# Layer-0 attention row maxima: mask bias moved from a PE accumulation into the Vector engine's max reduction

A Trainium2 kernel in raw Bass, reviewed for correctness before it was run.

## The reference

~~~python
import numpy as np
import jax
import jax.numpy as jnp
def _softmax(x, axis=-1):
    return jax.nn.softmax(x, axis=axis)
def _gelu(x):
    return jax.nn.gelu(x, approximate=True)
def _silu(x):
    return jax.nn.silu(x)
def _sigmoid(x):
    return jax.nn.sigmoid(x)
def _layernorm(x, axis=-1, eps=1e-05):
    m = jnp.mean(x, axis=axis, keepdims=True)
    v = jnp.var(x, axis=axis, keepdims=True)
    return (x - m) / jnp.sqrt(v + eps)
def _scatter_add(tgt, idx, src, axis=0):
    return tgt.at[idx].add(src)
def _segment_sum(src, seg, n):
    return jax.ops.segment_sum(src, seg, n)
kernel_name = 'mk_xattn_ffn_d2_seqx_r4_38396b'
def setup_inputs(seed: int=0):
    np.random.seed(seed)
    _w = jnp.asarray
    def _rec_inputs():
        import jax
        import jax.numpy as jnp
        _rk = jax.random.key(seed)
        x = -0.0002928 + 1 * jax.random.normal(jax.random.fold_in(_rk, 1), (64, 128, 256), jnp.float32)
        _lenS = 128 - jax.random.randint(jax.random.fold_in(_rk, 7), (64,), 0, max(1, 128 // 4) + 1, jnp.int32)
        _lenS2 = 128 - jax.random.randint(jax.random.fold_in(_rk, 8), (64,), 0, max(1, 128 // 4) + 1, jnp.int32)
        _ctx_1024P = jax.random.normal(jax.random.fold_in(_rk, 11), (64, 16, 256), jnp.float32)
        _ctx_1024c = jax.random.dirichlet(jax.random.fold_in(_rk, 511), 0.3 * jnp.ones((16,), jnp.float32), (64, 128))
        _ctx_1024t = jnp.einsum('bsk,bkd->bsd', _ctx_1024c, _ctx_1024P)
        _ctx_1024t = _ctx_1024t * jax.lax.rsqrt(jnp.mean(jnp.square(_ctx_1024t)) + 1e-12) * 0.953939
        ctx_1024 = -1.39393e-06 + 0.999914 * (_ctx_1024t + 0.3 * jax.random.normal(jax.random.fold_in(_rk, 611), (64, 128, 256), jnp.float32))
        _validS = jnp.arange(128)[None, :] < _lenS[:, None]
        _validS2 = jnp.arange(128)[None, :] < _lenS2[:, None]
        _causal = jnp.tril(jnp.ones((128, 128), dtype=bool))
        mask_Bx1xSxS2_if1 = jnp.where(jnp.ones((64, 1, 128, 128), dtype=bool), 1, 0).astype(jnp.int32)
        return (x, ctx_1024, _lenS2, mask_Bx1xSxS2_if1)
    x, ctx_1024, _lenS2, mask_Bx1xSxS2_if1 = _rec_inputs()
    def _L0_xattn_setup():
        import jax, jax.numpy as jnp
        import numpy as np
        D_MODEL = 256
        H = 16
        D_K = D_MODEL // H
        NEG_INF = -1000000000.0
        key = jax.random.key(seed)
        ks = jax.random.split(key, 12)
        B, S = (2, 512)
        scale = 1.0 / np.sqrt(D_MODEL)
        inp = {'q': jax.random.normal(ks[0], (B, S, D_MODEL), dtype=jnp.float32), 'k': jax.random.normal(ks[1], (B, S, D_MODEL), dtype=jnp.float32), 'v': jax.random.normal(ks[2], (B, S, D_MODEL), dtype=jnp.float32), 'mask': jnp.ones((B, 1, S, S), dtype=jnp.int32), 'w_q': jax.random.normal(ks[3], (D_MODEL, D_MODEL), dtype=jnp.float32) * scale, 'b_q': jnp.zeros((D_MODEL,), dtype=jnp.float32), 'w_k': jax.random.normal(ks[4], (D_MODEL, D_MODEL), dtype=jnp.float32) * scale, 'b_k': jnp.zeros((D_MODEL,), dtype=jnp.float32), 'w_v': jax.random.normal(ks[5], (D_MODEL, D_MODEL), dtype=jnp.float32) * scale, 'b_v': jnp.zeros((D_MODEL,), dtype=jnp.float32), 'w_o': jax.random.normal(ks[6], (D_MODEL, D_MODEL), dtype=jnp.float32) * scale, 'b_o': jnp.zeros((D_MODEL,), dtype=jnp.float32)}
        return inp
    _L0_xattn_all = _L0_xattn_setup()
    _L0_xattn_in = {k: v for k, v in _L0_xattn_all.items() if k in ('w_q', 'b_q', 'w_k', 'b_k', 'w_v', 'b_v', 'w_o', 'b_o')}
    del _L0_xattn_all
    def _L0_ffn_setup():
        import jax, jax.numpy as jnp
        import numpy as np
        EPS = 1e-05
        def _quantize(W):
            gamma = jnp.mean(jnp.abs(W))
            return jnp.clip(jnp.round(W / (gamma + EPS)), -1.0, 1.0)
        key = jax.random.key(seed)
        k_x, k_w1, k_b1, k_w2, k_b2 = jax.random.split(key, 5)
        n_embd = 256
        d_ff = 4 * n_embd
        B, S = (4, 1024)
        bound1 = 1.0 / np.sqrt(n_embd)
        bound2 = 1.0 / np.sqrt(d_ff)
        x = jax.random.normal(k_x, (B, S, n_embd), dtype=jnp.float32)
        W1 = jax.random.uniform(k_w1, (d_ff, n_embd), jnp.float32, -bound1, bound1)
        b1 = jax.random.uniform(k_b1, (d_ff,), jnp.float32, -bound1, bound1)
        W2 = jax.random.uniform(k_w2, (n_embd, d_ff), jnp.float32, -bound2, bound2)
        b2 = jax.random.uniform(k_b2, (n_embd,), jnp.float32, -bound2, bound2)
        return {'x': x, 'W1': W1, 'b1': b1, 'W2': W2, 'b2': b2}
    _L0_ffn_all = _L0_ffn_setup()
    _L0_ffn_in = {k: v for k, v in _L0_ffn_all.items() if k in ('W1', 'b1', 'W2', 'b2')}
    del _L0_ffn_all
    def _L1_xattn_setup():
        import jax, jax.numpy as jnp
        import numpy as np
        import math
        NEG = -1000000.0
        key = jax.random.key(seed)
        ks = jax.random.split(key, 8)
        B, S, D = (4, 512, 256)
        std = 1.0 / math.sqrt(D)
        return {'queries': jax.random.normal(ks[0], (B, S, D), jnp.float32), 'keys': jax.random.normal(ks[1], (B, S, D), jnp.float32), 'values': jax.random.normal(ks[2], (B, S, D), jnp.float32), 'valid_len': jax.random.randint(ks[3], (B,), 1, S, dtype=jnp.int64 if jax.config.jax_enable_x64 else jnp.int32), 'W_q': jax.random.normal(ks[4], (D, D), jnp.float32) * std, 'W_k': jax.random.normal(ks[5], (D, D), jnp.float32) * std, 'W_v': jax.random.normal(ks[6], (D, D), jnp.float32) * std, 'W_o': jax.random.normal(ks[7], (D, D), jnp.float32) * std}
    _L1_xattn_all = _L1_xattn_setup()
    _L1_xattn_in = {k: v for k, v in _L1_xattn_all.items() if k in ('W_q', 'W_k', 'W_v', 'W_o')}
    del _L1_xattn_all
    def _L1_ffn_setup():
        import jax, jax.numpy as jnp
        import numpy as np
        E = 8
        D = 256
        DO = 256
        R = 64
        H = 64
        B, T = (8, 512)
        key = jax.random.key(seed)
        ks = jax.random.split(key, 12)
        s = lambda k, shape, fan: jax.random.normal(k, shape, jnp.float32) / np.sqrt(fan)
        return {'x': jax.random.normal(ks[0], (B, T, D), jnp.float32), 'W_base': s(ks[1], (D, DO), D), 'b_base': jnp.zeros((DO,), jnp.float32), 'Wd1': s(ks[2], (E, D, H), D), 'bd1': jnp.zeros((E, H), jnp.float32), 'Wd2': s(ks[3], (E, H, D), H), 'bd2': jnp.zeros((E, D), jnp.float32), 'Wa_down': s(ks[4], (E, D, R), D), 'ba_down': jnp.zeros((E, R), jnp.float32), 'Wa_up': s(ks[5], (E, R, DO), R), 'ba_up': jnp.zeros((E, DO), jnp.float32)}
    _L1_ffn_all = _L1_ffn_setup()
    _L1_ffn_in = {k: v for k, v in _L1_ffn_all.items() if k in ('W_base', 'b_base', 'Wd1', 'bd1', 'Wd2', 'bd2', 'Wa_down', 'ba_down', 'Wa_up', 'ba_up')}
    del _L1_ffn_all
    return {'x': x, 'ctx_1024': ctx_1024, '_lenS2': _lenS2, 'mask_Bx1xSxS2_if1': mask_Bx1xSxS2_if1, 'L0_xattn_w_q': _L0_xattn_in['w_q'], 'L0_xattn_b_q': _L0_xattn_in['b_q'], 'L0_xattn_w_k': _L0_xattn_in['w_k'], 'L0_xattn_b_k': _L0_xattn_in['b_k'], 'L0_xattn_w_v': _L0_xattn_in['w_v'], 'L0_xattn_b_v': _L0_xattn_in['b_v'], 'L0_xattn_w_o': _L0_xattn_in['w_o'], 'L0_xattn_b_o': _L0_xattn_in['b_o'], 'L0_ffn_W1': _L0_ffn_in['W1'], 'L0_ffn_b1': _L0_ffn_in['b1'], 'L0_ffn_W2': _L0_ffn_in['W2'], 'L0_ffn_b2': _L0_ffn_in['b2'], 'L1_xattn_W_q': _L1_xattn_in['W_q'], 'L1_xattn_W_k': _L1_xattn_in['W_k'], 'L1_xattn_W_v': _L1_xattn_in['W_v'], 'L1_xattn_W_o': _L1_xattn_in['W_o'], 'L1_ffn_W_base': _L1_ffn_in['W_base'], 'L1_ffn_b_base': _L1_ffn_in['b_base'], 'L1_ffn_Wd1': _L1_ffn_in['Wd1'], 'L1_ffn_bd1': _L1_ffn_in['bd1'], 'L1_ffn_Wd2': _L1_ffn_in['Wd2'], 'L1_ffn_bd2': _L1_ffn_in['bd2'], 'L1_ffn_Wa_down': _L1_ffn_in['Wa_down'], 'L1_ffn_ba_down': _L1_ffn_in['ba_down'], 'L1_ffn_Wa_up': _L1_ffn_in['Wa_up'], 'L1_ffn_ba_up': _L1_ffn_in['ba_up']}
def reference(x, ctx_1024, _lenS2, mask_Bx1xSxS2_if1, L0_xattn_w_q, L0_xattn_b_q, L0_xattn_w_k, L0_xattn_b_k, L0_xattn_w_v, L0_xattn_b_v, L0_xattn_w_o, L0_xattn_b_o, L0_ffn_W1, L0_ffn_b1, L0_ffn_W2, L0_ffn_b2, L1_xattn_W_q, L1_xattn_W_k, L1_xattn_W_v, L1_xattn_W_o, L1_ffn_W_base, L1_ffn_b_base, L1_ffn_Wd1, L1_ffn_bd1, L1_ffn_Wd2, L1_ffn_bd2, L1_ffn_Wa_down, L1_ffn_ba_down, L1_ffn_Wa_up, L1_ffn_ba_up):
    import jax
    import jax.numpy as jnp
    def _L0_xattn_ref(q, k, v, mask, w_q, b_q, w_k, b_k, w_v, b_v, w_o, b_o):
        import jax, jax.numpy as jnp
        import numpy as np
        D_MODEL = 256
        H = 16
        D_K = D_MODEL // H
        NEG_INF = -1000000000.0
        B, S, _ = q.shape
        query = q @ w_q + b_q
        key_p = k @ w_k + b_k
        value = v @ w_v + b_v
        def split(x):
            return x.reshape(B, S, H, D_K).transpose(0, 2, 1, 3)
        query, key_p, value = (split(query), split(key_p), split(value))
        scores = jnp.einsum('bhqd,bhkd->bhqk', query, key_p) / jnp.sqrt(jnp.asarray(D_K, dtype=query.dtype))
        scores = jnp.where(mask == 0, NEG_INF, scores)
        attn = jax.nn.softmax(scores, axis=-1)
        out = jnp.einsum('bhqk,bhkd->bhqd', attn, value)
        out = out.transpose(0, 2, 1, 3).reshape(B, S, H * D_K)
        return out @ w_o + b_o
    def _L0_ffn_ref(x, W1, b1, W2, b2):
        import jax, jax.numpy as jnp
        import numpy as np
        EPS = 1e-05
        def _quantize(W):
            gamma = jnp.mean(jnp.abs(W))
            return jnp.clip(jnp.round(W / (gamma + EPS)), -1.0, 1.0)
        Wq1 = _quantize(W1)
        Wq2 = _quantize(W2)
        h = jax.nn.relu(jnp.einsum('bsd,fd->bsf', x, Wq1) + b1)
        out = jnp.einsum('bsf,df->bsd', h, Wq2) + b2
        return out
    def _L1_xattn_ref(queries, keys, values, valid_len, W_q, W_k, W_v, W_o):
        import jax, jax.numpy as jnp
        import numpy as np
        import math
        NEG = -1000000.0
        NUM_HEADS = 16
        B, S, D = queries.shape
        hd = D // NUM_HEADS
        def split_heads(x):
            return x.reshape(B, -1, NUM_HEADS, hd).transpose(0, 2, 1, 3)
        q = split_heads(queries @ W_q.T)
        k = split_heads(keys @ W_k.T)
        v = split_heads(values @ W_v.T)
        scale = 1.0 / math.sqrt(hd)
        scores = jnp.einsum('bhqd,bhkd->bhqk', q, k) * scale
        kpos = jnp.arange(scores.shape[-1])
        pad_mask = kpos[None, None, None, :] >= valid_len[:, None, None, None]
        scores = jnp.where(pad_mask, NEG, scores)
        attn = jax.nn.softmax(scores, axis=-1)
        out = jnp.einsum('bhqk,bhkd->bhqd', attn, v)
        out = out.transpose(0, 2, 1, 3).reshape(B, -1, D)
        return out @ W_o.T
    def _L1_ffn_ref(x, W_base, b_base, Wd1, bd1, Wd2, bd2, Wa_down, ba_down, Wa_up, ba_up):
        import jax, jax.numpy as jnp
        import numpy as np
        E = 8
        D = 256
        DO = 256
        R = 64
        H = 64
        B, T = (8, 512)
        base = jnp.einsum('btd,do->bto', x, W_base) + b_base
        h = jax.nn.relu(jnp.einsum('btd,edh->ebth', x, Wd1) + bd1[:, None, None, :])
        recon = jnp.einsum('ebth,ehd->ebtd', h, Wd2) + bd2[:, None, None, :]
        losses = jnp.mean((recon - x[None]) ** 2, axis=(2, 3))
        idx = jnp.argmin(losses, axis=0)
        a = jax.nn.relu(jnp.einsum('btd,bdr->btr', x, Wa_down[idx]) + ba_down[idx][:, None, :])
        adapter_out = jnp.einsum('btr,bro->bto', a, Wa_up[idx]) + ba_up[idx][:, None, :]
        return base + adapter_out
    x = x + _L0_xattn_ref(_layernorm(x, axis=-1), ctx_1024, ctx_1024, mask_Bx1xSxS2_if1, L0_xattn_w_q, L0_xattn_b_q, L0_xattn_w_k, L0_xattn_b_k, L0_xattn_w_v, L0_xattn_b_v, L0_xattn_w_o, L0_xattn_b_o)
    x = x + _L0_ffn_ref(_layernorm(x, axis=-1), L0_ffn_W1, L0_ffn_b1, L0_ffn_W2, L0_ffn_b2)
    x = x + _L1_xattn_ref(_layernorm(x, axis=-1), ctx_1024, ctx_1024, _lenS2, L1_xattn_W_q, L1_xattn_W_k, L1_xattn_W_v, L1_xattn_W_o)
    x = x + _L1_ffn_ref(_layernorm(x, axis=-1), L1_ffn_W_base, L1_ffn_b_base, L1_ffn_Wd1, L1_ffn_bd1, L1_ffn_Wd2, L1_ffn_bd2, L1_ffn_Wa_down, L1_ffn_ba_down, L1_ffn_Wa_up, L1_ffn_ba_up)
    return x
_drawn_inputs = setup_inputs
def setup_inputs(seed=0):
    import zlib
    import numpy as np
    out = dict(_drawn_inputs(seed))
    spreads = {'L0_xattn_b_q': (0.0, 0.423),
     'L0_xattn_b_k': (0.0, 2.0),
     'L0_xattn_b_v': (0.0, 0.1),
     'L0_xattn_b_o': (0.0, 0.1),
     'L1_ffn_b_base': (0.0, 2.0),
     'L1_ffn_bd1': (0.0, 0.8),
     'L1_ffn_bd2': (0.0, 0.8),
     'L1_ffn_ba_down': (0.0, 2.0),
     'L1_ffn_ba_up': (0.0, 2.0)}
    factors = {'L0_ffn_b1': 8.0,
     'L0_ffn_b2': 183.411,
     'L1_xattn_W_q': 8.0,
     'L1_xattn_W_k': 8.0,
     'L1_xattn_W_v': 8.0,
     'L1_xattn_W_o': 8.0,
     'L1_ffn_W_base': 8.0,
     'L1_ffn_Wd1': 8.0,
     'L1_ffn_Wd2': 8.0,
     'L1_ffn_Wa_down': 8.0,
     'L1_ffn_Wa_up': 8.0}
    for name, (base, spread) in spreads.items():
        noise = np.random.default_rng([zlib.crc32(name.encode()), seed]).standard_normal(out[name].shape)
        drawn = base * np.exp(spread * noise) if base else spread * noise
        out[name] = jnp.asarray(drawn.astype(out[name].dtype))
    for name, factor in factors.items():
        out[name] = (out[name] * factor).astype(out[name].dtype)
    return out
~~~

## The kernel before

This version passed the check below.

Parts that the change does not touch are left out, as marked.

~~~python
from contextlib import ExitStack
import numpy as np
import concourse.bass as bass
from concourse import mybir
F32 = mybir.dt.float32
F16 = mybir.dt.float16
BF16 = mybir.dt.bfloat16
I32 = mybir.dt.int32
U32 = mybir.dt.uint32
ALU = mybir.AluOpType
ACT = mybir.ActivationFunctionType
AX = mybir.AxisListType
RADD = bass.bass_isa.ReduceOp.add
P = 128
B = 64
D = 256
KD = D // P
H = 16
HD = D // H
F = 1024
KF = F // P
E = 8
R = 64
PB = 2
NP = B // PB
T = PB * P
AW = KD * R + D + 1
QUADS = 4 * PB
UNITS = 2 * PB
PAIRS = H // 2
UH = H // 2
ROWS = 4 * HD + 3
MASK_ROW = 4 * HD
EPS = 1e-5
ROUND = 1.5 * 2.0 ** 23
SCALE = 0.25
NEG = -1e30
BIG16 = 65504.0
M_DOWN = 2.0 ** -15
M_UP = -32768.0
NX = 6
NC = 4
NR = 3
XN = (1, 0, 1, 0)
BODY = 16
FIRST = -20
END = BODY * (NP - 1) + 84
DENSE = ("T2", "mT11", "rec2", "rec3", "O0", "rec4", "rec5", "q1", "rec6", "rec7", "v0", "T1", "mT00", "F1_0", "loss",
         "F1_1", "k0", "F1_2", "k1", "mT01", "F1_3", "T0", "O1", "down", "cnt", "q0", "up", "mT10", "T3", "F2",
         "hd0", "hd1", "v1", "rec0", "rec1")
def at(t, o):
    p, rest = divmod(t - o, BODY)
    return (p,) if rest == 0 and 0 <= p < NP else ()
def ring(l, p):
    return (2 * p + 5 * l) % NR
class Signal:
    def __init__(self, sem, per=1):
        self.sem, self.per, self.known = sem, per, {}
    def done(self, eng, p, n=None):
        if p < 0:
            return
        value = p * self.per + (self.per if n is None else n + 1)
        if self.known.get(eng, 0) < value:
            self.known[eng] = value
            eng.wait_ge(self.sem, value)
def build(nc, x, lens, mask, mask_t, wq0, bq0, wk0, bk0, wv0, bv0, wo0, bo0, w1t, b1, w2t, b2,
          wq1, wk1, wv1, wo1, w_base, wd1, bd1, wd2, bd2, adapters, ctx_in, out):
    with ExitStack() as ctx:
        def sb(name, shape, dt):
            return ctx.enter_context(nc.sbuf_tensor(name, shape, dt))
        def pb(name):
            return ctx.enter_context(nc.psum_tensor(name, [P, 512], F32))
        def sem(name):
            return ctx.enter_context(nc.semaphore(name))
        def signal(name, per=1):
            return Signal(sem(name), per)
        def dram(name, shape, dt):
            return nc.dram_tensor(name, shape, dt, kind="Internal").ap()
# ... lines 79 to 96 left out
        ident16 = sb("ident16", [P, P], F16)
        identb = sb("identb", [P, P], BF16)
        onesb = sb("onesb", [P, P], BF16)
        ones = sb("ones", [P, 1], F32)
        sel = sb("sel", [P, 2, 2 * HD], F32)
        mhalf = sb("mhalf", [P, PB], F32)
        kpos = sb("kpos", [B, P], F32)
        lens_c = sb("lens_c", [B, 1], I32)
        lens_r = sb("lens_r", [P, B], I32)
        len_f = sb("len_f", [B, 1], F32)
        len_k = sb("len_k", [B, 1], F32)
        lenpos = sb("lenpos", [P, B], F32)
        len_rows = sb("len_rows", [B, P], F16)
        const_rows = sb("const_rows", [1, 3, T], F16)
        gam = sb("gam", [P, 8], F32)
        xr = sb("xr", [P, NX, PB, D], F32)
        ctxT = sb("ctxT", [P, NC, KD * T], F32)
        xn = sb("xn", [P, 2, PB, D], F32)
        xT0 = sb("xT0", [P, KD, T], F32)
        xs16 = sb("xs16", [P, 2, KD, T], F16)
        xT2 = sb("xT2", [P, KD, T], F32)
        xT3 = sb("xT3", [P, 2, KD, T], F32)
        stats = sb("stats", [P, 4, PB, 6], F32)
        mv = sb("mv", [P, 4, PB, 2], F32)
        veps = sb("veps", [P, 4, PB], F32)
        rstd = sb("rstd", [P, 4, PB], F32)
        mq_ld = sb("mq_ld", [P, PB, P], I32)
        mt_ld = sb("mt_ld", [P, PB, P], I32)
        mqf = sb("mqf", [P, PB, P], F32)
        mtb = sb("mtb", [P, PB, P], BF16)
        allc = sb("allc", [P, PB], F32)
        anyc = sb("anyc", [P, PB], F32)
        anyb = sb("anyb", [P, T], BF16)
        bias0 = sb("bias0", [P, 2, PB, P], BF16)
        keep = sb("keep", [P, 2, PB, P], F32)
        packed = [[sb(f"packed{l}{j}", [P, 2, KD, T], F16) for j in range(2)] for l in range(2)]
        qs = sb("qs", [P, NR, H, T], F16)
        ks = sb("ks", [P, NR, H, T], F16)
        v2 = [sb(f"v2_{l}", [P, PB, PAIRS, 3, HD], F32) for l in range(2)]
        mx = sb("mx", [P, 2, PB, H], F32)
        m16 = sb("m16", [P, 2, PB, 2, H], F16)
        mrows = sb("mrows", [2 * H, 2, PB, P], F16)
        pT = sb("pT", [P, 4, 512], F32)
        rden = sb("rden", [P, 2, T], F32)
        attT = sb("attT", [P, 2, PB, 2, P], F32)
        work = sb("work", [P, 2, 2, T], F32)
        hhl = sb("hhl", [P, 2, KF, T], F16)
        hd = sb("hd", [P, E // 2, T], F32)
        dif = sb("dif", [P, 2, 2, KD, T], F32)
        acc = sb("acc", [P, E, PB], F32)
        lneg = sb("lneg", [1, PB, E], F32)
        lmax = sb("lmax", [1, PB, 8], F32)
        lidx = sb("lidx", [1, PB, 8], U32)
        adapter = sb("adapter", [P, PB, AW], F32)
        aT = sb("aT", [R + 2, T], F32)
        w1_ld = dif[:].rearrange("p a s k t -> p (a s k t)")
        w2_ld = hhl[:].rearrange("p a k t -> p (a k t)").bitcast(F32)
        bq_ld = work[0:65, 0, 0]
        bq_rest = work[0:65, 0, 1]
        bq_part = xs16[0:65, 0, 0].bitcast(BF16)
        S = pb("psS")
        X = pb("psX")
        V = pb("psV")
        DB = [pb(f"psD{k}") for k in range(5)]
# ... lines 161 to 169 left out
        cnt_ready = signal("cnt_ready")
        s_ready = [signal(f"s_ready{l}", QUADS) for l in range(2)]
        st_ready = [signal(f"st_ready{l}", QUADS) for l in range(2)]
        mT_ready = [signal(f"mT_ready{l}", PB) for l in range(2)]
# ... lines 174 to 192 left out
        a_relu = signal("a_relu", PB)
        max_done = [signal(f"max_done{l}", QUADS) for l in range(2)]
        m_high = [signal(f"m_high{l}", PB) for l in range(2)]
        m_low = [signal(f"m_low{l}", PB) for l in range(2)]
# ... lines 197 to 217 left out
        any_col = signal("any_col")
        bias_ready = signal("bias_ready", PB)
        veps_ready = [signal(f"veps_ready{s}") for s in range(4)]
        pow_done = [signal(f"pow_done{s}") for s in range(4)]
# ... lines 222 to 240 left out
        STACK = 16 * 9
# ... lines 242 to 245 left out
        def rows(w):
            return w.rearrange("(k p) n -> p k n", p=P)
        def col(b):
            return b.rearrange("(k p) -> p k", p=P)
        def everywhere(b):
            return b.rearrange("(a n) -> a n", a=1).to_broadcast([P, D])
        EARLY = [(wk[0][:], rows(wk0)), (bks[:], col(bk0)), (wq[0][:], rows(wq0)), (bob[:], everywhere(bo0)),
                 (wv[0][:], rows(wv0)), (bvb[:], everywhere(bv0))]
        EARLY += [(bq_ld[32 * k:32 * k + 1], bq0.rearrange("(a n) -> a n", a=1)) for k in range(3)]
        LATE = [(wo[0][:], rows(wo0)), (b2b[:], everywhere(b2)), (b1s[:], col(b1)), (wk[1][:], rows(wk1)),
# ... lines 256 to 262 left out
        def _(sp):
# ... lines 264 to 281 left out
            def stack(l, j, p):
# ... lines 283 to 294 left out
                if j:
                    if l:
                        src = len_dram[PB * p:PB * p + PB].rearrange("(o b) t -> o (b t)", o=1)
                    else:
                        src = const_dram[0:1]
                    sp.dma_start(dst[MASK_ROW:MASK_ROW + 1], src.unsqueeze(1).to_broadcast([1, H, T]))\
                        .then_inc(stacked[l][p % 2], 16)
            def maxima(l, p, b):
                mT_copied[l].done(sp, p, b)
                for n in range(2):
                    sp.dma_start(qs[MASK_ROW + 1 + n:MASK_ROW + 2 + n, ring(l, p), :, b * P:b * P + P],
                                 mrows[H * n:H * n + H, l, b]).then_inc(m_landed[l], 16)
            def gather(p):
# ... lines 308 to 318 left out
            load(0)
            with nc.allow_non_contiguous_dma(reason="biases, one or a few for each partition, once"):
                sp.wait_ge(bq_zero, 1)
                for dst, src in EARLY:
                    sp.dma_start(dst, src).then_inc(w_early, 16)
                sp.dma_start(lens_c[:], lens.rearrange("(n a) -> n a", a=1)).then_inc(len_loaded, 16)
                sp.dma_start(lens_r[:], lens.rearrange("(a n) -> a n", a=1).to_broadcast([P, B])).then_inc(len_loaded, 16)
                sp.dma_start(w1_ld.rearrange("p (k f) -> p k f", k=KD), rows(w1t)).then_inc(ffn_w_loaded, 16)
                sp.dma_start(w2_ld.rearrange("p (k d) -> p k d", k=KF), rows(w2t)).then_inc(ffn_w_loaded, 16)
# ... lines 328 to 334 left out
                for n in range(NR):
                    sp.dma_start(qs[MASK_ROW:MASK_ROW + 1, n], const_dram[1:2].unsqueeze(1).to_broadcast([1, H, T]))\
                        .then_inc(rows_loaded, 16)
                    for k in range(2):
                        sp.dma_start(ks[MASK_ROW + 1 + k:MASK_ROW + 2 + k, n],
                                     const_dram[2:3].unsqueeze(1).to_broadcast([1, H, T])).then_inc(rows_loaded, 16)
            for t in range(FIRST, END):
                for p in at(t, -14):
# ... lines 343 to 369 left out
        @block.gpsimd
        def _(pool):
            nc.gpsimd.memset(work[0:65, 0, 0], 0.0).then_inc(bq_zero, 1)
            nc.gpsimd.memset(ident[:], 0.0).then_inc(consts_set, 1)
            nc.gpsimd.memset(sel[:], 0.0).then_inc(consts_set, 1)
            nc.gpsimd.memset(ones[:], 1.0).then_inc(consts_ready, 1)
            nc.gpsimd.memset(onesb[:], 1.0).then_inc(consts_ready, 1)
            nc.gpsimd.memset(mhalf[:], -0.5).then_inc(consts_ready, 1)
            nc.gpsimd.iota(kpos[:], pattern=[[1, P]], base=0, channel_multiplier=0,
                           allow_small_or_imprecise_dtypes=True).then_inc(consts_ready, 1)
            pool.wait_ge(consts_set, 2)
            nc.gpsimd.affine_select(out=ident[:], in_=ident[:], compare_op=ALU.not_equal, fill=1.0,
                                    base=0, pattern=[[-1, P]], channel_multiplier=1).then_inc(consts_set, 1)
            nc.gpsimd.memset(sel[:, 0, 0:HD], 1.0).then_inc(consts_ready, 1)
            nc.gpsimd.memset(sel[:, 1, HD:2 * HD], 1.0).then_inc(consts_ready, 1)
            pool.wait_ge(consts_set, 3)
            nc.gpsimd.tensor_copy(ident16[:], ident[:]).then_inc(consts_ready, 1)
            nc.gpsimd.tensor_copy(identb[:], ident[:]).then_inc(consts_ready, 1)
            pool.wait_ge(consts_ready, 8)
            def mask_parts(p):
                pool.wait_ge(mask_loaded[p % 2], 32 * (p // 2 + 1))
                all_col.done(pool, p - 1)
                bias_ready.done(pool, p - 1)
                nc.gpsimd.tensor_scalar(mqf[:], mq_ld[:], 0.0, None, ALU.is_equal).then_inc(mask_q.sem, 1)
                cnt_ready.done(pool, p - 1)
                keep_ready.done(pool, p - 1)
                nc.gpsimd.tensor_scalar(mtb[:], mt_ld[:], 0.0, None, ALU.is_equal).then_inc(mask_k.sem, 1)
            def mask_bias(p):
                all_col.done(pool, p)
                mask_q.done(pool, p)
                s_ready[0].done(pool, p - 2)
                for b in range(PB):
                    nc.gpsimd.tensor_scalar(bias0[:, p % 2, b], mqf[:, b], allc[:, b:b + 1], NEG, ALU.subtract,
                                            ALU.mult).then_inc(bias_ready.sem, 1)
            def rstd_of(s, p):
                moments[s].done(pool, p)
                pow_done[s].done(pool, p - 1)
                nc.gpsimd.tensor_scalar(veps[:, s], mv[:, s, :, 1], EPS, None, ALU.add).then_inc(veps_ready[s].sem, 1)
                veps_ready[s].done(pool, p)
                normed[s].done(pool, p - 1)
                nc.gpsimd.tensor_tensor(rstd[:, s], veps[:, s], mhalf[:], ALU.pow).then_inc(pow_done[s].sem, 1)
                pow_done[s].done(pool, p)
                if s == 0:
                    all_col.done(pool, p)
                    rstd_ready[0].done(pool, p - 1)
                    nc.gpsimd.tensor_scalar(anyc[:], allc[:], -1.0, 1.0, ALU.mult, ALU.add).then_inc(any_col.sem, 1)
                    any_col.done(pool, p)
                    nc.gpsimd.tensor_tensor(rstd[:, s], rstd[:, s], anyc[:], ALU.mult).then_inc(rstd_ready[s].sem, 1)
                    rstd_ready[s].done(pool, p)
                if s == 2:
                    nc.gpsimd.tensor_tensor(rstd[:, s], rstd[:, s], lenpos[:, PB * p:PB * p + PB], ALU.mult)\
                        .then_inc(rstd_ready[s].sem, 1)
                    rstd_ready[s].done(pool, p)
            def normalise(s, p):
                if s in (0, 1):
                    T_ready[s + 2].done(pool, p - 3)
                    T_ready[s].done(pool, p - 1)
                else:
                    T_ready[s - 2].done(pool, min(p + 2, NP - 1))
                    T_ready[s].done(pool, p - 1)
                for b in range(PB):
                    nc.gpsimd.tensor_scalar(xn[:, XN[s], b], xr[:, p % NX, b], mv[:, s, b, 0:1], rstd[:, s, b:b + 1],
                                            ALU.subtract, ALU.mult).then_inc(normed[s].sem, 1)
            def add_bias(n, p):
                normed[n].done(pool, p)
                nc.gpsimd.tensor_tensor(xr[:, p % NX], xr[:, p % NX],
                                        (b2b if n else bob)[:].unsqueeze(1).to_broadcast([P, PB, D]),
                                        ALU.add).then_inc(bias_added[n].sem, 1)
            def apply_mask(p, j):
                exp_done[0].done(pool, p, j)
                keep_ready.done(pool, p)
                blk = pT[:, j % 4].rearrange("p (a t) -> p a t", a=4)
                nc.gpsimd.tensor_tensor(blk, blk, keep[:, p % 2, j // 4].unsqueeze(1).to_broadcast([P, 4, P]),
                                        ALU.mult).then_inc(masked.sem, 1)
            for t in range(FIRST, END):
# ... lines 445 to 611 left out
        def _(dve):
            def quantise(n):
# ... lines 614 to 617 left out
                if step == 0:
                    dve.wait_ge(gamma_sum, w + 1)
                    nc.vector.tensor_scalar(gam[:, 4 + w:5 + w], gam[:, 2 + w:3 + w], 1.0 / (F * D), EPS, ALU.mult,
                                            ALU.add).then_inc(quant, 1)
                elif step == 1:
                    nc.vector.reciprocal(gam[:, 6 + w:7 + w], gam[:, 4 + w:5 + w]).then_inc(quant, 1)
                elif step == 2:
                    nc.vector.tensor_scalar(ld, ld, gam[:, 6 + w:7 + w], ROUND, ALU.mult, ALU.add).then_inc(quant, 1)
                elif step == 3:
                    nc.vector.tensor_scalar(ld, ld, ROUND, 1.0, ALU.subtract, ALU.min).then_inc(quant, 1)
                else:
                    nc.vector.tensor_scalar(dst[:].rearrange("p k n -> p (k n)"), ld, -1.0, None, ALU.max)\
                        .then_inc(quant, 1)
            def statistics(s, p):
# ... lines 632 to 644 left out
            def any_of(p):
                mask_q.done(dve, p)
                any_col.done(dve, p - 1)
                bias_ready.done(dve, p - 1)
                nc.vector.tensor_reduce(allc[:], mqf[:], AX.X, ALU.min).then_inc(all_col.sem, 1)
            def any_rows(p):
                cnt_ready.done(dve, p)
# ... lines 652 to 654 left out
                masked.done(dve, p - 2)
                nc.vector.scalar_tensor_tensor(out=keep[:, p % 2].rearrange("p b t -> p (b t)"), in0=src, scalar=P - 0.5,
                                               in1=mtb[:].rearrange("p b t -> p (b t)"), op0=ALU.is_gt,
                                               op1=ALU.is_ge).then_inc(keep_ready.sem, 1)
            def low(l, j, p):
                (k_high if j else q_high)[l].done(dve, p)
                src = bank[f"{'qk'[j]}{l}"]
                sig = (k_low if j else q_low)[l]
                if l == 0 and j:
                    for m in range(KD):
                        ins = nc.vector.scalar_tensor_tensor(out=packed[l][j][:, 1, m], in0=src[:, m * T:m * T + T],
                                                             scalar=bks[:, m:m + 1], in1=packed[l][j][:, 0, m],
                                                             op0=ALU.add, op1=ALU.subtract)
                    ins.then_inc(sig.sem, 1)
                else:
                    nc.vector.tensor_tensor(packed[l][j][:, 1].rearrange("p m t -> p (m t)"), src[:],
                                            packed[l][j][:, 0].rearrange("p m t -> p (m t)"), ALU.subtract)\
                        .then_inc(sig.sem, 1)
            def values0(p):
                v_ready[0].done(dve, p)
                mix_ready[0].done(dve, p - 1)
                for b in range(PB):
                    ins = nc.vector.tensor_tensor(v2[0][:, b, :, 0:3:2, :],
                                                  bank["v0"][:, b * D:b * D + D].rearrange("p (a s d) -> p a s d", a=PAIRS, s=2),
                                                  bvb[:].rearrange("p (a s d) -> p a s d", a=PAIRS, s=2), ALU.add)
                ins.then_inc(v0_copied.sem, 1)
            def maximum(l, p, j):
                b, half, s = j // 4, j % 4 // 2, j % 2
                s_ready[l].done(dve, p, j)
                m_low[l].done(dve, p - 1, b)
                nc.vector.reduce_max(mx[:, l, b, half * UH + s:half * UH + s + UH - 1:2],
                                     S[:].rearrange("p (a t) -> p a t", a=4), AX.X).then_inc(max_done[l].sem, 1)
            def split_max(l, p, b):
                max_done[l].done(dve, p, 4 * b + 3)
                mT_ready[l].done(dve, p - 1, b)
                nc.vector.tensor_scalar(m16[:, l, b, 0], mx[:, l, b], M_DOWN, None, ALU.mult).then_inc(m_high[l].sem, 1)
                m_high[l].done(dve, p, b)
                nc.vector.scalar_tensor_tensor(out=m16[:, l, b, 1], in0=mx[:, l, b], scalar=M_DOWN, in1=m16[:, l, b, 0],
                                               op0=ALU.mult, op1=ALU.subtract).then_inc(m_low[l].sem, 1)
            def scale_out(l, p, b):
                mix_ready[l].done(dve, p, 2 * b + 1)
                if b:
                    scaled[l].done(dve, p, 0)
                else:
                    scaled[l].done(dve, p - 1)
                nc.vector.reciprocal(rden[:, l], V[:, T:2 * T]).then_inc(recip_done[l].sem, 1)
                recip_done[l].done(dve, p, b)
                o_ready[l].done(dve, p - 1)
                nc.vector.tensor_tensor(attT[:, l, b].rearrange("p h t -> p (h t)"), V[:, 0:T], rden[:, l], ALU.mult)\
                    .then_inc(scaled[l].sem, 1)
            def add_att(l, p):
                o_ready[l].done(dve, p)
                if l == 0:
                    bias_added[0].done(dve, p)
                normed[2 * l].done(dve, p)
                blk = xr[:, p % NX].rearrange("p b d -> p (b d)")
                nc.vector.tensor_tensor(blk, bank[f"O{l}"][:], blk, ALU.add).then_inc(att_added[l].sem, 1)
            def x_lows(p):
                xT_copied[1].done(dve, p)
                nc.vector.tensor_tensor(xs16[:, 1].rearrange("p k t -> p (k t)"), bank["T1"][:],
                                        xs16[:, 0].rearrange("p k t -> p (k t)"), ALU.subtract).then_inc(x_low.sem, 1)
            def h_lows(p, j):
# ... lines 717 to 719 left out
            def add_ffn(p):
                f2_ready.done(dve, p)
                bias_added[1].done(dve, p)
                blk = xr[:, p % NX].rearrange("p b d -> p (b d)")
                nc.vector.tensor_tensor(blk, bank["F2"][:], blk, ALU.add).then_inc(ffn_added.sem, 1)
            def differences(p, m):
                rec_ready.done(dve, p, m)
# ... lines 727 to 730 left out
                for s in range(2):
                    for k in range(KD):
                        nc.vector.scalar_tensor_tensor(
                            out=dif[:, m % 2, s, k], in0=bank[f"rec{2 * m + s}"][:, k * T:k * T + T],
                            scalar=bd2s[:, 2 * m + s, k:k + 1], in1=xT3[:, p % 2, k], op0=ALU.add,
                            op1=ALU.subtract).then_inc(diffed.sem, 1)
            def choose(p):
# ... lines 738 to 743 left out
                for b in range(PB):
                    nc.vector.max(lmax[:, b], lneg[:, b]).then_inc(best_loss.sem, 1)
                if p:
                    dve.wait_ge(gathered, 16 * PB * p)
# ... lines 748 to 750 left out
            def add_up(p):
                up_ready.done(dve, p)
                blk = xr[:, p % NX].rearrange("p b d -> p (b d)")
                nc.vector.tensor_tensor(blk, bank["up"][:], blk, ALU.add).then_inc(y_ready.sem, 1)
            for k, value in enumerate((0.0, BIG16, M_UP)):
                nc.vector.memset(const_rows[:, k], value).then_inc(rows_set, 1)
# ... lines 757 to 779 left out
            for t in range(FIRST, END):
# ... lines 781 to 830 left out
                if t == 0:
                    dve.wait_ge(ffn_w_loaded, 32)
                    for w, ld in enumerate((w1_ld, w2_ld)):
                        nc.vector.tensor_reduce(gam[:, w:w + 1], ld, AX.X, ALU.add, apply_absolute_value=True)\
                            .then_inc(gamma_part, 1)
                if 2 <= t < 12:
                    quantise(t - 2)
                if t == 12:
                    dve.wait_ge(quant, 10)
        @block.tensor
        def _(pe):
            holder = {}
            def claim(place, consumer, p, n=None):
                if place in holder:
                    last, pair, event = holder[place]
                    last.done(pe, pair, event)
                holder[place] = (consumer, p, n)
            def dense(name, consumer, p, n=None):
                claim(DENSE.index(name) % 5, consumer, p, n)
                return bank[name]
            def turn(s, p):
                dst = dense(f"T{s}", x_low if s == 1 else xT_copied[s], p)
                normed[s].done(pe, p)
                for k in range(KD):
                    for b in range(PB):
                        ins = nc.tensor.transpose(dst[:, k * T + b * P:k * T + b * P + P],
                                                  xn[:, XN[s], b, k * P:k * P + P], ident[:])
                ins.then_inc(T_ready[s].sem, 1)
            def count(p):
                dst = dense("cnt", keep_ready, p)
                mask_k.done(pe, p)
                nc.tensor.matmul(dst[:, 0:T], onesb[:], mtb[:].rearrange("p b t -> p (b t)"), start=True, stop=True)\
                    .then_inc(cnt_ready.sem, 1)
            def keys(l, p):
                dst = dense(f"k{l}", k_low[l], p)
                pe.wait_ge(ctx_loaded[p % 2], 16 * (p // 2 + 1))
                for m in range(KD):
                    for k in range(KD):
                        ins = nc.tensor.matmul(dst[:, m * T:m * T + T], wk[l][:, k, m * P:m * P + P],
                                               ctxT[:, p % NC, k * T:k * T + T], start=(k == 0), stop=(k == KD - 1))
                ins.then_inc(k_ready[l].sem, 1)
            def queries(l, p):
                dst = dense(f"q{l}", q_low[l], p)
                xT_copied[2 * l].done(pe, p)
                src = (xT2 if l else xT0)
                if l == 0:
                    any_row.done(pe, p)
                for m in range(KD):
                    for k in range(KD):
                        ins = nc.tensor.matmul(dst[:, m * T:m * T + T], wq[l][:, k, m * P:m * P + P], src[:, k],
                                               start=(k == 0), stop=(l == 1 and k == KD - 1))
                    if l == 0:
                        ins = nc.tensor.matmul(dst[:, m * T:m * T + T], bqr[:, m * P:m * P + P], anyb[0:65],
                                               start=False, stop=True)
                ins.then_inc(q_ready[l].sem, 1)
            def values(l, p):
                dst = dense(f"v{l}", v1_copied if l else v0_copied, p)
                for b in range(PB):
                    for k in range(KD):
                        ins = nc.tensor.matmul(dst[:, b * D:b * D + D], ctxT[:, p % NC, k * T + b * P:k * T + b * P + P],
                                               wv[l][:, k], start=(k == 0), stop=(k == KD - 1))
                ins.then_inc(v_ready[l].sem, 1)
            def scores(l, p, j):
                b, half, s, r = j // 4, j % 4 // 2, j % 2, ring(l, p)
                claim("S", max_done[l], p, j)
                if j == 0:
                    pe.wait_ge(stacked[l][p % 2], STACK * (p // 2 + 1))
                t0 = b * P
                if l == 0:
                    bias_ready.done(pe, p, b)
                    nc.tensor.matmul(S[:].rearrange("p (a t) -> p a t", a=4), identb[:],
                                     bias0[:, p % 2, b].unsqueeze(1).to_broadcast([P, 4, P]), start=True, stop=False)
                for a in range(4):
                    h = half * UH + 2 * a + s
                    ins = nc.tensor.matmul(S[:, a * P:a * P + P], qs[0:MASK_ROW + l, r, h, t0:t0 + P],
                                           ks[0:MASK_ROW + l, r, h, t0:t0 + P], start=(l == 1),
                                           stop=(l == 1 or a == 3))
                ins.then_inc(s_ready[l].sem, 1)
            def turn_max(l, p, b):
                dst = dense(f"mT{l}{b}", mT_copied[l], p, b)
                m_low[l].done(pe, p, b)
                nc.tensor.matmul(dst[0:2 * H, 0:P], m16[:, l, b].rearrange("p n h -> p (n h)"), ident16[:],
                                 start=True, stop=True).then_inc(mT_ready[l].sem, 1)
            def scores_t(l, p, j):
                b, half, s, r = j // 4, j % 4 // 2, j % 2, ring(l, p)
                claim("X", exp_done[l], p, j)
                if j % 4 == 0:
                    pe.wait_ge(m_landed[l], 32 * (PB * p + b + 1))
                t0 = b * P
                for a in range(4):
                    h = half * UH + 2 * a + s
                    ins = nc.tensor.matmul(X[:, a * P:a * P + P], ks[0:ROWS, r, h, t0:t0 + P],
                                           qs[0:ROWS, r, h, t0:t0 + P], start=True, stop=True)
                ins.then_inc(st_ready[l].sem, 1)
            def mix(l, p, u):
                b, half = u // 2, u % 2
                if half == 0:
                    claim("V", scaled[l], p, b)
                if u == 0:
                    (v1_copied if l else v0_copied).done(pe, p)
                (exp_done[1] if l else masked).done(pe, p, 2 * u + 1)
                for part in range(2):
                    for s in range(2):
                        for a in range(4):
                            w = sel[:, s]
                            if part == 0:
                                w = v2[l][:, b, 4 * half + a, s:s + 2].rearrange("p s d -> p (s d)")
                            ins = nc.tensor.matmul(
                                V[32 * a:32 * a + 32, (2 * part + half) * P:(2 * part + half) * P + P], w,
                                pT[:, (2 * u + s) % 4, a * P:a * P + P], start=(s == 0), stop=(s == 1))
                ins.then_inc(mix_ready[l].sem, 1)
            def output(l, p):
                dst = dense(f"O{l}", att_added[l], p)
                scaled[l].done(pe, p)
                for b in range(PB):
                    for k in range(KD):
                        ins = nc.tensor.matmul(dst[:, b * D:b * D + D], attT[:, l, b, k], wo[l][:, k],
                                               start=(k == 0), stop=(k == KD - 1))
                ins.then_inc(o_ready[l].sem, 1)
            def ffn_up(p, j):
                dst = dense(f"F1_{j}", h_relu, p, 2 * j + 1)
                x_low.done(pe, p)
                for m in range(2):
                    f0 = (2 * j + m) * P
                    for n in range(2 * KD):
                        k, part = n // 2, n % 2
                        ins = nc.tensor.matmul(dst[:, m * T:m * T + T], w1q[:, k, f0:f0 + P], xs16[:, part, k],
                                               start=(n == 0), stop=(n == 2 * KD - 1))
                ins.then_inc(f1_ready.sem, 1)
            def ffn_down(p, b):
                dst = dense("F2", ffn_added, p) if b == 0 else bank["F2"]
                h_low.done(pe, p)
                for n in range(2 * KF):
                    ins = nc.tensor.matmul(dst[:, b * D:b * D + D], hhl[:, n % 2, n // 2, b * P:b * P + P],
                                           w2q[:, n // 2], start=(n == 0), stop=(n == 2 * KF - 1))
                if b:
                    ins.then_inc(f2_ready.sem, 1)
            def hidden(p, j):
                dst = dense(f"hd{j}", hd_relu, p, 2 * j + 1)
                xT_copied[3].done(pe, p)
                for m in range(2):
                    e0 = 2 * (2 * j + m)
                    for k in range(KD):
                        ins = nc.tensor.matmul(dst[:, m * T:m * T + T], wd1s[:, k, e0:e0 + 2].rearrange("p e r -> p (e r)"),
                                               xT3[:, p % 2, k], start=(k == 0), stop=(k == KD - 1))
                ins.then_inc(hd_ready.sem, 1)
            def reconstruct(p, m):
                dst = [dense(f"rec{2 * m + s}", diffed, p, 4 * m + 2 * s + 1) for s in range(2)]
                hd_relu.done(pe, p, m)
                for k in range(KD):
                    for s in range(2):
                        half = slice(R * s, R * s + R)
                        ins = nc.tensor.matmul(dst[s][:, k * T:k * T + T], wd2s[half, m, k * P:k * P + P], hd[half, m],
                                               start=True, stop=True)
                ins.then_inc(rec_ready.sem, 1)
            def losses(p):
                dst = dense("loss", loss_out, p)
                squared.done(pe, p)
                nc.tensor.matmul(dst[0:1, 0:E * PB], ones[:], acc[:].rearrange("p e b -> p (e b)"), start=True, stop=True)\
                    .then_inc(loss_ready.sem, 1)
            def down(p):
                dst = dense("down", a_relu, p)
                pe.wait_ge(gathered, 16 * PB * (p + 1))
                for b in range(PB):
                    for k in range(KD):
                        ins = nc.tensor.matmul(dst[0:R, b * P:b * P + P], adapter[:, b, k * R:k * R + R],
                                               xT3[:, p % 2, k, b * P:b * P + P], start=(k == 0), stop=(k == KD - 1))
                ins.then_inc(down_ready.sem, 1)
            def up(p):
                dst = dense("up", y_ready, p)
                a_relu.done(pe, p)
                for b in range(PB):
                    for k in range(KD):
                        nc.tensor.matmul(dst[:, b * D:b * D + D], xT3[:, p % 2, k, b * P:b * P + P], wb[:, k],
                                         start=(k == 0), stop=False)
                    ins = nc.tensor.matmul(dst[:, b * D:b * D + D], aT[:, b * P:b * P + P],
                                           adapter[0:R + 2, b, KD * R:KD * R + D], start=False, stop=True)
                ins.then_inc(up_ready.sem, 1)
            pe.wait_ge(w_early, 16 * len(EARLY))
            pe.wait_ge(consts_ready, 8)
            pe.wait_ge(bq_steps, 9)
            for t in range(FIRST, END):
                if t == 0:
                    pe.wait_ge(w_late, 16 * len(LATE))
                    pe.wait_ge(rows_loaded, 16 * 3 * NR)
                    pe.wait_ge(dve_set, 3)
                if t == 21:
                    pe.wait_ge(quant, 10)
                for l in range(2):
                    for j in range(QUADS):
# ... lines 1021 to 1078 left out
_ARGS = [
# ... lines 1080 to 1087 left out
_TRANSPOSED = {"w1t", "w2t", "wq1", "wk1", "wv1", "wo1"}
# ... lines 1089 to 1100 left out
def kernel(**inputs):
# ... lines 1102 to 1105 left out
    for name, key in _ARGS:
# ... lines 1107 to 1111 left out
        args.append(nc.dram_tensor(f"in_{name}", a.shape, mybir.dt.from_np(a.dtype), kind="ExternalInput").ap())
# ... lines 1113 to 1115 left out
    args.append(nc.dram_tensor("in_adapters", a.shape, F32, kind="ExternalInput").ap())
    a = lay_out_ctx(np.asarray(inputs["ctx_1024"]))
    arrays["in_ctx"] = a
    args.append(nc.dram_tensor("in_ctx", a.shape, F32, kind="ExternalInput").ap())
    y = nc.dram_tensor("out_y", (B, P, D), F32, kind="ExternalOutput").ap()
# ... lines 1121 to 1125 left out
~~~

## The change

The layer-0 score bank no longer receives the mask bias through an identity matmul. The PE writes plain scores, and the Vector engine adds the bias and takes the row maximum in one `tensor_tensor_reduce` per head. This takes one 512-column matmul off the PE for each quad, and one wait for each `b` of a pair. The bias tile becomes F32, a small scratch tile `dump` takes the unused elementwise result, and the reuse wait on `bias0` now follows its new reader.

~~~diff
--- before.py
+++ after.py
@@ -126,9 +126,10 @@
         mtb = sb("mtb", [P, PB, P], BF16)
         allc = sb("allc", [P, PB], F32)
         anyc = sb("anyc", [P, PB], F32)
         anyb = sb("anyb", [P, T], BF16)
-        bias0 = sb("bias0", [P, 2, PB, P], BF16)
+        bias0 = sb("bias0", [P, 2, PB, P], F32)
+        dump = sb("dump", [P, 4, P], BF16)
         keep = sb("keep", [P, 2, PB, P], F32)
         packed = [[sb(f"packed{l}{j}", [P, 2, KD, T], F16) for j in range(2)] for l in range(2)]
         qs = sb("qs", [P, NR, H, T], F16)
         ks = sb("ks", [P, NR, H, T], F16)
@@ -396,9 +397,9 @@
                 nc.gpsimd.tensor_scalar(mtb[:], mt_ld[:], 0.0, None, ALU.is_equal).then_inc(mask_k.sem, 1)
             def mask_bias(p):
                 all_col.done(pool, p)
                 mask_q.done(pool, p)
-                s_ready[0].done(pool, p - 2)
+                max_done[0].done(pool, p - 2)
                 for b in range(PB):
                     nc.gpsimd.tensor_scalar(bias0[:, p % 2, b], mqf[:, b], allc[:, b:b + 1], NEG, ALU.subtract,
                                             ALU.mult).then_inc(bias_ready.sem, 1)
             def rstd_of(s, p):
@@ -681,10 +682,21 @@
             def maximum(l, p, j):
                 b, half, s = j // 4, j % 4 // 2, j % 2
                 s_ready[l].done(dve, p, j)
                 m_low[l].done(dve, p - 1, b)
-                nc.vector.reduce_max(mx[:, l, b, half * UH + s:half * UH + s + UH - 1:2],
-                                     S[:].rearrange("p (a t) -> p a t", a=4), AX.X).then_inc(max_done[l].sem, 1)
+                if l:
+                    nc.vector.reduce_max(mx[:, l, b, half * UH + s:half * UH + s + UH - 1:2],
+                                         S[:].rearrange("p (a t) -> p a t", a=4), AX.X).then_inc(max_done[l].sem, 1)
+                    return
+                bias_ready.done(dve, p, b)
+                if p or j:
+                    max_done[0].done(dve, p, j - 1)
+                for a in range(4):
+                    h = half * UH + s + 2 * a
+                    ins = nc.vector.tensor_tensor_reduce(
+                        out=dump[:, a], in0=S[:, a * P:a * P + P], in1=bias0[:, p % 2, b], scale=1.0, scalar=-3e38,
+                        op0=ALU.add, op1=ALU.max, accum_out=mx[:, l, b, h:h + 1])
+                ins.then_inc(max_done[l].sem, 1)
             def split_max(l, p, b):
                 max_done[l].done(dve, p, 4 * b + 3)
                 mT_ready[l].done(dve, p - 1, b)
                 nc.vector.tensor_scalar(m16[:, l, b, 0], mx[:, l, b], M_DOWN, None, ALU.mult).then_inc(m_high[l].sem, 1)
@@ -895,17 +907,12 @@
                 claim("S", max_done[l], p, j)
                 if j == 0:
                     pe.wait_ge(stacked[l][p % 2], STACK * (p // 2 + 1))
                 t0 = b * P
-                if l == 0:
-                    bias_ready.done(pe, p, b)
-                    nc.tensor.matmul(S[:].rearrange("p (a t) -> p a t", a=4), identb[:],
-                                     bias0[:, p % 2, b].unsqueeze(1).to_broadcast([P, 4, P]), start=True, stop=False)
                 for a in range(4):
                     h = half * UH + 2 * a + s
                     ins = nc.tensor.matmul(S[:, a * P:a * P + P], qs[0:MASK_ROW + l, r, h, t0:t0 + P],
-                                           ks[0:MASK_ROW + l, r, h, t0:t0 + P], start=(l == 1),
-                                           stop=(l == 1 or a == 3))
+                                           ks[0:MASK_ROW + l, r, h, t0:t0 + P], start=True, stop=True)
                 ins.then_inc(s_ready[l].sem, 1)
             def turn_max(l, p, b):
                 dst = dense(f"mT{l}{b}", mT_copied[l], p, b)
                 m_low[l].done(pe, p, b)
~~~

## The check

The check is the build for the chip, then a run in the instruction-level simulator with its race detector on. The run must end, and the outputs must be finite and agree with the reference within bounds. The ways it can end:

A. it passes
B. a data race: two accesses to the same memory (SBUF, PSUM or DRAM) that nothing orders, a PSUM bank conflict among them
C. a semaphore race: a wait that different increments can meet, or an increment or clear that is not ordered with a wait and can change what the wait sees
D. deadlock or hang: instructions wait on each other for ever, whether the build finds the cycle, the simulator stops, or the run times out
E. NaN or inf turns up in an output or on the way
F. wrong values: finite, but they differ from the reference by more than the check allows
G. a read of memory that was never written or still holds another tile's data, or an access out of bounds
H. the build refuses the kernel: no space, an operand or instruction that the hardware rules do not allow, or a check of the builder such as low-precision accumulation
I. the chip stops the program with an error

## The review, before the run

**`bias0`, Pool to DVE.** The only reader is now `maximum(0, p, j)`, which waits `bias_ready.done(dve, p, b)`, value 2p+b+1. Pool writes one increment per `b`, so the count is exact. The slot is `p % 2`, and Pool waits `max_done[0].done(pool, p - 2)`, value 8(p-2)+8, which covers all eight quads of the earlier user. Keeping `s_ready` there would have left a race, and it was replaced.

**`dump`.** The four operations of one quad write `dump[:, 0]` to `dump[:, 3]`, which are disjoint. The next quad waits `max_done[0].done(dve, p, j - 1)`. For j=0 this is n=-1, value 8p, meaning every earlier quad. The guard `if p or j` skips only the first call. No other shown line uses `dump`.

**Bank S.** `claim("S", max_done[l], p, j)` still makes the PE wait for the previous consumer. The increment sits on the last of the four reductions. One increment after several ordered operations on one engine is already used in `values0` and `low`. The total stays eight per pair, so `split_max` at 4b+3 and every other waiter see the same values.

**PSUM flags.** Each layer-0 quarter is now one matmul with `start=True, stop=True`. The PSUM page says such a start clears written-bits over the whole bank but leaves the data. No later matmul accumulates there, and layer 1 already ran this form. All 512 columns are written.

**`mx`.** The head index `half * UH + s + 2 * a` gives s, s+2, s+4, s+6 in each half, the same set as the old strided slice. It matches the PE's `half * UH + 2 * a + s`. Reuse is still guarded by `m_low[l].done(dve, p - 1, b)`.

**Removed PE wait on `bias_ready`.** The PE no longer reads `bias0`. Its other operands in the shown code have their own waits (`any_row`, `normed`, `masked`, `stacked`). `identb` is still covered by `consts_ready` and has no use left in the shown lines.

**Deadlock.** DVE already depended on `bias_ready` through the PE and `s_ready`, so that edge is not new. The self-wait targets an earlier instruction in DVE order. The Pool wait moves from the end of scores to the end of maxima for a pair two bodies (32 trips) back. The schedule lines are not shown, so a same-trip cycle is not fully excluded, but the added delay is the four reductions of one quad.

**Operands.** `S[:, a * P:a * P + P]`, `bias0[:, p % 2, b]` and `dump[:, a]` are all [128, 128], and the accumulator output is [128, 1] F32. There is one PSUM input and one SBUF input, which satisfies the one-PSUM-input rule. Both inputs are F32 and all start at partition 0.

**Space.** `bias0` grows from 1 KiB to 2 KiB per partition and `dump` adds 1 KiB. Summing the shown tiles plus the implied weights gives about 189 KiB before and 191 KiB after. The SBUF page puts the usable size near 208 KiB on trn2.

**Numerics.** The mask is all ones, so `mqf` and `allc` are 0 and the bias is -0.0. The maximum is then over plain scores, started from -3e38, which is finite in fp32. Even if the accumulator saw bf16-rounded values, the maximum is only a softmax shift that cancels between numerator and denominator. A shift error of a few tenths is harmless. For a masked row, -1e30 still fits bf16 in `dump`.

**Least trusted place.** This is the new `tensor_tensor_reduce` call itself. It does not occur elsewhere in the shown kernel, and it pairs `ALU.add` with `ALU.max`, an initial scalar of -3e38 and a bf16 `out`. The builder could refuse the operation pair, or treat the bf16 output as low-precision accumulation. The F32 accumulator and the max operation argue against the second.

Chances: A 0.75, B 0.04, C 0.01, D 0.03, E 0.01, F 0.03, G 0.01, H 0.11, I 0.01.

Forecast: A

## The result

The version passed the check. It also gave the right result on a Trainium2 chip.

## An earlier try

An earlier version of this change failed with a data race:

~~~text
RaceCondition: Single-core race (core 0)
WRITE(dump) without proper synchronization with prior op WRITE(dump) which is DVE instruction #30, but this WRITE is only synchronized with DVE instructions through #29.
Prior Instruction I-9882 : DVE TENSOR_TENSOR_REDUCE_ADD_MAX wait:S[bias_ready]>=1 out=[dt.float32@dump_set:[[128, 128], [1, 128]], dt.float32@mx_set:[[64, 128], [1, 1]]] in=[dt.float32@psS_set:[[512, 128], [1, 128]], dt.float32@bias0_set:[[512, 128], [1, 128]], -300000000000000000000000000000000000000, 1] isa_opcode=174 verify=True op_name=TENSOR_TENSOR_REDUCE_ADD_MAX rd1_en=True subdim=0 shape=CustomDveShape.TTSS imm2=0.0 row=1 perf_max=0 stateful=False 
Current Instruction I-9883 : DVE TENSOR_TENSOR_REDUCE_ADD_MAX out=[dt.float32@dump_set:[[128, 128], [1, 128]], dt.float32@mx_set+2:[[64, 128], [1, 1]]] in=[dt.float32@psS_set+128:[[512, 128], [1, 128]], dt.float32@bias0_set:[[512, 128], [1, 128]], -300000000000000000000000000000000000000, 1] isa_opcode=174 verify=True op_name=TENSOR_TENSOR_REDUCE_ADD_MAX rd1_en=True subdim=0 shape=CustomDveShape.TTSS imm2=0.0 row=1 perf_max=0 stateful=False 
~~~

From that version to this one:

~~~diff
--- before.py
+++ after.py
@@ -122,19 +122,19 @@
         rstd = sb("rstd", [P, 4, PB], F32)
         mq_ld = sb("mq_ld", [P, PB, P], I32)
         mt_ld = sb("mt_ld", [P, PB, P], I32)
         mqf = sb("mqf", [P, PB, P], F32)
         mtb = sb("mtb", [P, PB, P], BF16)
         allc = sb("allc", [P, PB], F32)
         anyc = sb("anyc", [P, PB], F32)
         anyb = sb("anyb", [P, T], BF16)
         bias0 = sb("bias0", [P, 2, PB, P], F32)
-        dump = sb("dump", [P, P], F32)
+        dump = sb("dump", [P, 4, P], BF16)
         keep = sb("keep", [P, 2, PB, P], F32)
         packed = [[sb(f"packed{l}{j}", [P, 2, KD, T], F16) for j in range(2)] for l in range(2)]
         qs = sb("qs", [P, NR, H, T], F16)
         ks = sb("ks", [P, NR, H, T], F16)
         v2 = [sb(f"v2_{l}", [P, PB, PAIRS, 3, HD], F32) for l in range(2)]
         mx = sb("mx", [P, 2, PB, H], F32)
         m16 = sb("m16", [P, 2, PB, 2, H], F16)
         mrows = sb("mrows", [2 * H, 2, PB, P], F16)
         pT = sb("pT", [P, 4, 512], F32)
@@ -687,19 +687,19 @@
                     nc.vector.reduce_max(mx[:, l, b, half * UH + s:half * UH + s + UH - 1:2],
                                          S[:].rearrange("p (a t) -> p a t", a=4), AX.X).then_inc(max_done[l].sem, 1)
                     return
                 bias_ready.done(dve, p, b)
                 if p or j:
                     max_done[0].done(dve, p, j - 1)
                 for a in range(4):
                     h = half * UH + s + 2 * a
                     ins = nc.vector.tensor_tensor_reduce(
-                        out=dump[:], in0=S[:, a * P:a * P + P], in1=bias0[:, p % 2, b], scale=1.0, scalar=-3e38,
+                        out=dump[:, a], in0=S[:, a * P:a * P + P], in1=bias0[:, p % 2, b], scale=1.0, scalar=-3e38,
                         op0=ALU.add, op1=ALU.max, accum_out=mx[:, l, b, h:h + 1])
                 ins.then_inc(max_done[l].sem, 1)
             def split_max(l, p, b):
                 max_done[l].done(dve, p, 4 * b + 3)
                 mT_ready[l].done(dve, p - 1, b)
                 nc.vector.tensor_scalar(m16[:, l, b, 0], mx[:, l, b], M_DOWN, None, ALU.mult).then_inc(m_high[l].sem, 1)
                 m_high[l].done(dve, p, b)
                 nc.vector.scalar_tensor_tensor(out=m16[:, l, b, 1], in0=mx[:, l, b], scalar=M_DOWN, in1=m16[:, l, b, 0],
                                                op0=ALU.mult, op1=ALU.subtract).then_inc(m_low[l].sem, 1)
~~~

## Which parts matter

Each of these was run through the same check:

- the change without its part at lines 685 to 686 (from `nc.vector.reduce_max(mx[:, l, b, half * UH + s:half * UH + s + UH - 1:`) of the kernel before: passed the check
- the change without its part at lines 899 to 902 (from `if l == 0:`) of the kernel before: was refused by the build ("AssertionError: matmul: lhsT has dtype dt.bfloat16 and rhs dt.float32; when either input is float32 or float32r both must have the same dtype (the compiler back end fails NEFF generation with NCC_IBIR034 "Mixing of 32-bit and non-32-bit Matmult inputs not supported"); tensor_copy one operand into a tile of the other's dtype /   line 1133, in kernel: build(nc, *args, y) /   line 852, in build: @block.tensor")

## Why

**`dump` inside one quad.** This is the place the earlier try decides. That version had `dump = sb("dump", [P, P], F32)` and `out=dump[:]`, so all four reductions of a quad wrote the same bytes.

The detector stopped on I-9882 and I-9883. I-9882 carries `wait:S[bias_ready]>=1`, and `p * self.per + (self.per if n is None else n + 1)` equals 1 only for pair 0, b 0. It reads `psS_set` and writes `mx_set` at offset 0, so it is a = 0. I-9883 reads `psS_set+128` and writes `mx_set+2`, so it is a = 1.

Both run on DVE, and program order alone did not count as synchronization: the second write was ordered only "through #29" while the first was #30. Now `out=dump[:, a]` gives each of the four its own slice, so no two writes in a quad overlap. The bf16 dtype is not shown to matter for the race; four F32 slices were not run. It does halve the scratch, to 1 KiB per partition.

**`dump` between quads.** `max_done[0].done(dve, p, j - 1)` makes the first reduction of a quad wait for the last reduction of the quad before. For j = 0 the value is 8p, so quad 0 of pair p waits for all eight quads of pair p-1. The earlier try already had this wait; it could not order writes within a quad. Dropping it was not run.

**Bank S.** `claim("S", max_done[l], p, j)` makes the PE's next claim of S wait until the last of the four reductions increments. That increment is attached once, after the loop, so a pair still yields eight. Inside the loop it would give 32 per pair, and the PE could overwrite S while DVE still reads it (not run).

**PSUM flags.** With the identity matmul gone, the first writer of each quarter is the score matmul, and it now has `start=True, stop=True`. The old `start=(l == 1)` would have left layer 0 adding onto earlier contents wherever the written bits were set (not run).

**`bias0` and its dtype.** The wait for the bias moved with its reader, from the PE to `bias_ready.done(dve, p, b)`. The reuse wait in Pool became `max_done[0].done(pool, p - 2)`, which names the new reader directly. Keeping `s_ready` was not run. Pool also waits `all_col.done(pool, p)`, which DVE increments, so another edge might have covered it.

The F32 tile does not go with the old matmul; whether the new reduction needs an F32 tile was not run. With the matmul left in, the build refused a bf16 `identb` against an F32 `bias0`.

**Values.** The mask is all ones, so `mqf` and `allc` are 0 and the bias is -0.0. The head index `half * UH + s + 2 * a` covers the same columns of `mx` as the old slice. The maximum only shifts the softmax.

**What stays open.** The run that kept the plain `reduce_max` for layer 0, with no bias at all, also passed. The check therefore does not show that the bias is added, or that bf16 `dump` is harmless with -1e30 in a row. No run used a mask with zeros, and nothing shown gives a time, so the saving on the PE is not measured.

## On a chip

The version was right on a Trainium2 chip, but for the same kind of input, where the bias is -0.0, so masked rows remain untried there too (this rests on `setup_inputs`, whose mask is all ones). A simulator pass alone would leave open whether the ordering holds in silicon: the Trainium skill, "VectorE: DVE Perf Modes", reports that DVE's drain between operations does not make a dependent read on the same engine safe without a wait. It gives no measurement for two writes to the same bytes.

## The review in hindsight

The forecast was right. The deciding step was to treat `dump` as a buffer with its own hazards: "The four operations of one quad write `dump[:, 0]` to `dump[:, 3]`, which are disjoint", followed by the value 8p for j = 0. The earlier try failed at exactly the first of these two points, so that paragraph closed the real risk with lines of code.

The mask argument also held. The review worked out that the bias is -0.0, and the run with the plain maximum shows that this check passes without the bias.

The place named as least trusted, the `tensor_tensor_reduce` call with `ALU.add` and `ALU.max`, proved acceptable to the builder.

One flaw: "Keeping `s_ready` there would have left a race" is stated as fact. No run shows it. `mask_bias` first waits `all_col.done(pool, p)`, which a DVE instruction increments, and whether that instruction follows the maxima of pair p-2 depends on the loop that places the calls. "Might have left a race" is all that the lines support.

## What to carry to other kernels

When a reduction is split into several instructions, check the unwanted elementwise output as carefully as the result. Two writes to the same scratch from one engine, with no wait between them, counted as a race here. A separate slice for each instruction removed that overlap, and the reuse of the slices still has to be checked for a wait. When a tile's reader moves to another engine, move its ready wait and its reuse wait, and check the dtype against every reader left. If leaving the new arithmetic out still passes, the check does not show that it is right.
